# A change to a kernel

A Trainium2 kernel in raw Bass. Each change is traced through the code before it is run; then its result is given, and at the end why.

## The inputs

From the reference program:

~~~python
kernel_name = 'mk_gnn_resnorm_d2_gnn_r32_2d070c'
~~~

The reference program's inputs, by name, type and shape:

~~~text
x: float32 [3125, 64]
src: int32 [53125]
dst: int32 [53125]
edge_attr_3: float32 [53125, 3]
edge_attr_64: float32 [53125, 64]
L0_gnn_W: float32 [8, 64, 64]
L0_gnn_root: float32 [64, 64]
L0_gnn_gamma: float32 [64]
L0_gnn_beta: float32 [64]
L1_gnn_W1: float32 [64, 128]
L1_gnn_b1: float32 [128]
L1_gnn_W2: float32 [128, 64]
L1_gnn_b2: float32 [64]
L1_gnn_bn_gamma: float32 [64]
L1_gnn_bn_beta: float32 [64]
~~~

## The kernel

This version passes the check below. Parts that the changes do not touch are left out, as marked.

~~~python
import math
from contextlib import ExitStack
import concourse.bass as bass
from concourse import mybir
F32 = mybir.dt.float32
I32 = mybir.dt.int32
I16 = mybir.dt.int16
U8 = mybir.dt.uint8
F8 = mybir.dt.float8e4
BF16 = mybir.dt.bfloat16
ALU = mybir.AluOpType
ACT = mybir.ActivationFunctionType
AX = mybir.AxisListType
def gnn_two_layers(nc, x, src, dst, ea3, ea64, wk_d, root_d, gamma0, beta0,
                   w1_d, b1_d, w2_d, b2_d, gamma1, beta1, out):
    P = 128
    N, C = x.shape
# ... lines 18 to 21 left out
    SLOTS = 4
    CH = 8
    T = -(-E // (P * CH * SLOTS)) * CH * SLOTS
    NCH = T // CH
    AHEAD = 2 * SLOTS
    STEP = 2
# ... lines 28 to 31 left out
    ZW = KIN * WIN
# ... lines 33 to 35 left out
    PN = 125
    EVEN = PN // 16 * 16
    NT = N // PN
# ... lines 39 to 45 left out
    REST = E - FULL * P
    BLK = -(-T // P)
    LASTROWS = FULL - (BLK - 1) * P
    TB = T - (BLK - 1) * P
    GROUP = 2
    GWIN = 20
    PAIRS = NT * GWIN
    G = T // GROUP
    GPC = CH // GROUP
    NA = -(-(N + GWIN) // 4) * 4
    MB = 2
    MANY = 3
    KEPT = 4
    FEW_FROM = NCH - 2 * SLOTS
    TURN = MANY * SLOTS
    PAIRS_TURN = MANY
    TPA = 4
    AB = TPA * PN
    NAB = -(-N // AB)
    SPLIT = 3
    OVER_AT = 3
    WARM = 12
    TPP = 2 * TPA
    TAKEN = CH - 1
    TAKE_FROM, TAKE_TO = SLOTS - 1, NCH - 2 * SLOTS + 1
    TAKES = TAKE_TO - TAKE_FROM
    LEAD = 3
    assert (TAKE_TO - 1 - STEP) // STEP + 1 == (NCH - AHEAD) // STEP
# ... lines 74 to 80 stand in the diff
    NOWHERE = -8192.0
    MAGIC = 12582912.0
    EPS = 1e-5
    assert N == PN * NT and NB <= 4 and BLK == 4 and D == 3 and NK == 8 and NAB == 7 and NB * TPP >= NT > (NB - 1) * TPP
    assert NCH // STEP == NT + 1 and GPC == 4 and GPC % MANY == 1 and (FEW_FROM - 1 + GPC - 1) % MANY == 1 and FEW_FROM % STEP == 0
    assert all(N - (T - (FINAL - 2 * (NB - 1 - b)) * CH) * (WIN - 1) >= b * TPB * PN for b in range(1, NB))
    assert N - (T - FINAL * CH) * (WIN - 1) >= NE and 0 < NT - EARLY <= TPB
    assert NCH % SLOTS == 0 and TAKE_TO <= NCH - SLOTS and TAKE_TO * CH * P <= E
    assert 0 <= LASTROWS < TB and P == 2 * C and HID == P and FULL == T - 1 and GPC % MB == 0
    ctx = ExitStack()
    with ctx:
        def sb(name, shape, dt=F32):
            return ctx.enter_context(nc.sbuf_tensor(name, shape, dt))
        def sem(name):
            return ctx.enter_context(nc.semaphore(name))
        adj = sb("adj", [P, NT, NA], U8)
        src_col = sb("src_col", [P, T], I32)
        idx = sb("idx", [P, AHEAD * CH], I32)
        dst_col = sb("dst_col", [P, T])
        rel = sb("rel", [P, T + STEP * CH])
        comb = sb("comb", [P, T + STEP * CH])
        srcp = sb("srcp", [P, T + STEP * CH])
        missed_row = sb("missed_row", [P, 1])
        missed_any = sb("missed_any", [1, 2], I32)
        base_f = sb("base_f", [1, T + 1])
        base = sb("base", [1, T], I32)
        turn = sb("turn", [1, G], I32)
        basis = sb("basis", [P, T + STEP * CH, KIN])
# ... lines 109 to 123 left out
        whot = sb("whot", [P, 2, CH, ZW])
# ... lines 125 to 129 left out
        xs = sb("xs", [P, NT, PARTS * C], BF16)
        late = xs[:, :, :].rearrange("p t c -> p (t c)").bitcast(F32)
# ... lines 132 to 149 left out
        hots = [u[0:PN, N - (2 - b) * (HOTS // 4):N - (1 - b) * (HOTS // 4)].bitcast(F8) for b in range(2)]
        made = z_sb[0:TAKES, :, :, :, :].rearrange("p b t k w -> p (b t k w)")
        src_taken = made[:, HOTS // 4:HOTS // 4 + P].bitcast(I32)
        made = made[:, 0:HOTS // 4].bitcast(U8)
        above = whot[0:TAKES, :, :, :].rearrange("p s t w -> p (s t w)")[:, 0:HOTS // 2].bitcast(I16)
# ... lines 155 to 180 left out
        sq = whot[0:PN, :, :, :].rearrange("p s t w -> p (s t w)")[:, 0:NT * C].rearrange("p (t c) -> p t c", c=C)
# ... lines 182 to 191 left out
        unused = sb("unused", [PN, 1])
# ... lines 193 to 197 left out
        ln_rstd = sb("ln_rstd", [PN, NT])
        over = h.rearrange("p t c -> p (t c)").bitcast(I32)[:, 0:NA // 4]
        over_f = sq.rearrange("p t c -> p (t c)")[:, 0:NA // 4]
        over_row = sb("over_row", [PN, 1])
        fb_idx = sb("fb_idx", [P, 1], I32)
        fb_rel = sb("fb_rel", [P, 2])
        fb_hot = sb("fb_hot", [P, RW])
        fb_whot = rows[:, 1, :, :].rearrange("p t c -> p (t c)")[:, 0:CH * ZW].rearrange(
            "p (t k w) -> p t k w", k=KIN, w=WIN)
        table = basis[0:PN, :, :].rearrange("p t k -> p (t k)").bitcast(BF16)[:, 0:NT * SPLIT * C].rearrange(
            "p (t c) -> p t c", c=SPLIT * C)
        h_c = basis[:, :, :].rearrange("p t k -> p (t k)")[:, 0:NB * AB].rearrange("p (q n) -> p q n", q=NB)
        x1_dram = nc.dram_tensor("x1_scratch", (N, C), F32).ap()
        codes_dram = nc.dram_tensor("codes_scratch", (TAKES, HOTS), U8).ap()
        ps = ctx.enter_context(nc.psum_tensor("ps", [P, 8, 512], F32))
        z_ps, t_ps, m_ps = ps[:, 0:2, :], ps[:, 2:4, :], ps[:, 4:4 + MANY, :]
        taken_ps = ps[:, 7, 0:PARTS * C]
        sum_banks = ps[:, 2:6, :]
        hot = fb_hot[:, :].rearrange("p (t w) -> p t w", w=WIN)
        iota_p = tile_starts[:, 0:WIN]
        missed_ps = ps[0:1, 3, 2 * RW + C:2 * RW + C + 1]
        xt_ps, xroot_ps = ps[0:C, 2, 2 * RW:2 * RW + PN], ps[0:PN, 3, 2 * RW:2 * RW + C]
        pads_set = sem("pads_set")
        src_loaded, dst_loaded, ea3_loaded = sem("src_loaded"), sem("dst_loaded"), sem("ea3_loaded")
        x_loaded, weights_loaded = sem("x_loaded"), sem("weights_loaded")
        late_loaded = sem("late_loaded")
        src_taken_loaded, codes_stored = sem("src_taken_loaded"), sem("codes_stored")
# ... lines 225 to 231 stand in the diff
        ends_f_ready = sem("ends_f_ready")
        SRC, DST = 1, 2
        turned = sem("turned")
        ends_ready, basis_in = sem("ends_ready"), sem("basis_in")
        SRC_COL, BASE_F, BASE, DST_COL = 1, 2, 3, 4
        rel_ready, beyond_ready = sem("rel_ready"), sem("beyond_ready")
        base_spread, missed_ready, missed_summed, flag_ready = (
            sem("base_spread"), sem("missed_ready"), sem("missed_summed"), sem("flag_ready"))
        over_ready, over_summed, over_flag_ready = sem("over_ready"), sem("over_summed"), sem("over_flag_ready")
        xt_turned, xt_ready, xroot_done, xroot_ready = (
            sem("xt_turned"), sem("xt_ready"), sem("xroot_done"), sem("xroot_ready"))
        idx_ready, idx_loaded = sem("idx_ready"), sem("idx_loaded")
        begun = sem("begun")
        gathered = [[sem(f"gathered{s}{half}") for half in "ab"] for s in range(SLOTS)]
# ... lines 246 to 252 stand in the diff
        agg_done, adj_kept = sem("agg_done"), sem("adj_kept")
        fb_ea, fb_z, fb_zsb, fb_done = sem("fb_ea"), sem("fb_z"), sem("fb_zsb"), sem("fb_done")
        fb_fetched = [sem("fb0_fetched"), sem("fb1_fetched")]
        fb_idx_ready = [sem("fb0_idx_ready"), sem("fb1_idx_ready")]
        fb_w, fb_t = [sem("fb0_w"), sem("fb1_w")], [sem("fb0_t"), sem("fb1_t")]
        fb_step, fb_added = [sem("fb0_step"), sem("fb1_step")], [sem("fb0_added"), sem("fb1_added")]
        counts_loaded, early_folded, early_step, early_summed = (
            [sem(f"{n}{e}") for e in range(2)] for n in (
                "counts_loaded", "early_folded", "early_step", "early_summed"))
        mean_ready, early_centred, early_squared, early_sq_summed = (
            [sem(f"{n}{e}") for e in range(2)] for n in (
                "mean_ready", "early_centred", "early_squared", "early_sq_summed"))
        squares_begun = sem("squares_begun")
        fold_ready, counted, folded = sem("fold_ready"), sem("counted"), sem("folded")
        var_known = sem("var_known")
        h_ready = sem("h_ready")
        h_summed = sem("h_summed")
        sq_summed = sem("sq_summed")
        sums_ready = sem("sums_ready")
        squared = sem("squared")
        vars_ready = sem("vars_ready")
        std_ready = sem("std_ready")
        scaled = sem("scaled")
        y_ready, exp_ready = sem("y_ready"), sem("exp_ready")
        relu_added, elu_ready = sem("relu_added"), sem("elu_ready")
        ln_summed = sem("ln_summed")
        ln_sq_summed = [sem("ln_sq_summed0"), sem("ln_sq_summed1")]
# ... lines 280 to 299 left out
        def bank_of(phase, g):
            return g % MB if phase is None else (phase + g) % MANY
# ... lines 302 to 339 left out
        def _(sp):
# ... lines 341 to 352 left out
            load_rows(ea3_rows[:, :, :, :].rearrange("p b e d -> p b (e d)"), ea3, ea3_loaded, D)
            for at in (slice(0, EVEN), slice(EVEN, PN)):
                sp.dma_start(x_raw[at], node_major(x)[at]).then_inc(x_loaded, 16)
            sp.dma_start(x_now[:, :], x[0:PN, :]).then_inc(x_copied, 16)
            sp.dma_start(root[:, :], root_d).then_inc(weights_loaded, 16)
            sp.dma_start(wk[:, :, :], wk_d.rearrange("k i o -> i k o")).then_inc(weights_loaded, 16)
            sp.dma_start(b1[:, :], b1_d.rearrange("(p a) -> p a", a=1)).then_inc(weights_loaded, 16)
            for n, v in enumerate((b2_d, gamma1, beta1)):
                for half in range(2):
                    sp.dma_start(cols[C * half:C * (half + 1), n:n + 1], v.rearrange("(c a) -> c a", a=1)
                                 ).then_inc(cols_loaded, 16)
            def load_ea(c, s):
                sp.wait_ge(z_done, c * 2 + 2)
                sp.dma_start(rows[:, s, :, C:P], ea64_full[:, bass.ds(c * CH, CH), :]).then_inc(ea_loaded[s], 16)
            def load_x(n):
                sp.wait_ge(xt_turned, n)
                sp.sem_inc(begun, 1)
                sp.dma_start(x_now[:, :], x[bass.ds(n * PN, PN), :]).then_inc(x_copied, 16)
            def load_codes(c, par):
                sp.dma_start(codes[par], codes_dram[bass.ds(c - TAKE_FROM, 1), :].to_broadcast([P, HOTS])
                             ).then_inc(codes_loaded[par], 16)
            for s in range(SLOTS):
                load_ea(s, s)
            sp.wait_ge(codes_stored, 16)
            load_codes(TAKE_FROM, TAKE_FROM % 2)
            def load_chunk(i, s, taken_too=True):
                c = i * SLOTS + s
                load_ea(c, s)
# ... lines 381 to 387 stand in the diff
                for s in range(SLOTS):
                    load_chunk(i, s)
            for c in range(TAKE_TO // SLOTS * SLOTS, NCH - SLOTS):
                load_chunk(c // SLOTS, c % SLOTS, taken_too=(c < TAKE_TO))
            def load_counts(e, b):
                ts = bank_tiles(0, b)
                if b >= 2:
                    sp.wait_ge(early_folded[e], b - 1)
                sp.dma_start(cnt_rows[:, :], agg[0:1, 1, ts[0] * PN:(ts[-1] + 1) * PN].rearrange(
                    "o (t p) -> o t p", p=PN)).then_inc(counts_loaded[e], 16)
            sp.wait_ge(added, reached(1) * CH + 2 * CH)
            load_counts(0, 1)
            for s in range(SLOTS - 1):
                load_chunk(NCH // SLOTS - 1, s, taken_too=False)
# ... lines 402 to 408 stand in the diff
            for low in (0, C):
                sp.dma_start(w1[low:low + C, :], w1_d).then_inc(late_loaded, 16)
            sp.dma_start(w2[:, :], w2_d).then_inc(late_loaded, 16)
            for n, v in enumerate((gamma0, beta0)):
                sp.dma_start(vecs[:, n, :], v.rearrange("(a c) -> a c", a=1).to_broadcast([PN, C])
                             ).then_inc(late_loaded, 16)
            sp.wait_ge(z_done, NCH * 2)
            sp.dma_start(rows[0:REST, SLOTS - 1, CH - 1, C:P], ea64[FULL * P:E, :]).then_inc(ea_rest_loaded, 16)
            sp.wait_ge(ea_rest_loaded, 16)
            sp.dma_start(rows[:, SLOTS - 1, 0:CH - 1, C:P], ea64_full[:, FULL - CH + 1:FULL, :]).then_inc(
                ea_loaded[SLOTS - 1], 16)
            sp.wait_ge(added, reached(3) * CH + 2 * CH)
            load_counts(0, 3)
            sp.wait_ge(flag_ready, 1)
            flag = sp.value_load(missed_any[0:1, 0:1], min_val=0, max_val=1 << 30)
            with sp.If(flag > 0):
                sp.wait_ge(agg_done, 1)
                with sp.Fori(0, FULL) as t:
                    sp.wait_ge(fb_added[0], t * NR + 1)
                    sp.dma_start(rows[:, 0, 0, C:P], ea64[bass.ds(t * P, P), :]).then_inc(fb_ea, 16)
                sp.wait_ge(fb_added[0], FULL * NR + 1)
                sp.dma_start(rows[0:REST, 0, 0, C:P], ea64[FULL * P:E, :]).then_inc(fb_ea, 16)
                sp.wait_ge(fb_added[0], T * NR + 1)
                for b in range(1, NB):
                    load_counts(1, b)
            for b in range(NB):
                sp.wait_ge(out_ready, b + 1)
# ... lines 436 to 441 left out
        def _(pool):
# ... lines 443 to 448 left out
            def gather_chunk(r, n, in_step=True, last=False, one_taken=True):
# ... lines 450 to 455 left out
                for t in range(TAKEN if one_taken else CH):
                    if in_step and t % GROUP == 0:
                        pool.wait_ge(m_ready, c * GPC + (t // GROUP + 1 - LEAD * GPC))
# ... lines 459 to 465 left out
            for c in range(SLOTS):
                gather_chunk(0, c, in_step=False, one_taken=(c >= TAKE_FROM))
# ... lines 468 to 491 left out
        def _(pe):
# ... lines 493 to 511 left out
            def turn_x():
                nc.tensor.transpose(xt_ps, x_now[:, :], ident[0:PN, 0:PN]).then_inc(xt_turned, 1)
            def through_root(j):
                pe.wait_ge(xt_ready, j + 1)
                nc.tensor.matmul(xroot_ps, xt[:, :], root[:, :], start=True, stop=True).then_inc(xroot_done, 1)
            ALL = slice(0, CH)
            def count_pairs(c, g, n, par, phase):
                t = g * GROUP + n
                if n == 0:
                    if t % (CH // 2) == 0:
                        pe.wait_ge(oh_ready, c * 2 + (t // (CH // 2) + 1))
                    pe.wait_ge(adj_kept, c * GPC + (g + 1 + KEPT - (MB if phase is None else MANY)))
                return nc.tensor.matmul(m_ps[0:PN, bank_of(phase, g), 0:PAIRS], ohp[:, par, t, :], pair[:, par, t, :],
                                        start=(n == 0), stop=(n == GROUP - 1), skip_group_check=True)
            def carry_over(c, g, par, bank):
                t = g * GROUP + GROUP - 1
                at = pe.value_load(bass.AP(turn, offset=c * GPC + g, ap=[[G, 1], [1, 1]]))
                nc.tensor.matmul(
                    m_ps[0:PN, bank, 0:PAIRS].rearrange("p (j w) -> p j w", w=GWIN)[:, :, 0],
                    ohp[:, par, t, :],
                    bass.AP(pair, offset=at + (par * CH + t) * PAIRS, ap=[[2 * CH * PAIRS, P], [GWIN, NT]]),
                    start=False, stop=True, skip_group_check=True).then_inc(m_ready, 1)
            def sums_of(rows_of, par, first, ts):
                return sum_banks[rows_of, par, first + ts.start * WIN:first + ts.stop * WIN]
            def sum_ea(par, z_of, ts=ALL):
                nc.tensor.matmul(sums_of(slice(C, P), par, RW, ts), ident[:, C:P], z_of[:, ts, NK, :],
                                 start=True, stop=True)
            def through_kernels(par, z_of, ready, ts=ALL):
                for k in range(NK):
                    low = C * (k % 2)
                    last = nc.tensor.matmul(sums_of(slice(low, low + C), par, 0, ts), wk[:, k, :], z_of[0:C, ts, k, :],
                                            start=(k < 2), stop=(k >= NK - 2))
                last.then_inc(ready, 1)
            def count_edges(par, hot_of, ts=ALL):
                return nc.tensor.matmul(sums_of(slice(0, C), par, RW, ts), upper_halves(ones[:, 0:C]),
                                        upper_halves(hot_of)[:, ts, NK * WIN:ZW], start=True, stop=True)
            def take_rows(c, par, t):
                if t == min(SHARES):
                    pe.wait_ge(hots_ready, c - (TAKE_FROM - 1))
                    if not isinstance(c, int) or c > TAKE_FROM:
# ... lines 552 to 561 stand in the diff
                return i * (GATHERED - 16) + (GATHERED - 16 * (s >= TAKE_FROM))
            pe.wait_ge(weights_loaded, 48)
            pe.wait_ge(t_ready, 2)
            count_pairs(0, 0, 0, 0, phase_of(0))
            count_pairs(0, 0, 1, 0, phase_of(0)).then_inc(m_ready, 1)
            def chunk(i, s, phase, next_phase, first=False, turns=True, one_taken=True, takes_next=True,
                      sums_missed=False):
                c, par = i * SLOTS + s, s % 2
                prev, two = 1 - par, i * (SLOTS // STEP) + s // STEP
                for t in range(CH):
                    g, n = t // GROUP, t % GROUP
                    if g + 1 < GPC:
                        count_pairs(c, g + 1, n, par, phase)
                    else:
                        count_pairs(i * SLOTS + (s + 1), 0, n, prev, next_phase)
                    if n == GROUP - 1:
                        carry_over(c, g, par, bank_of(phase, g + 1) if g + 1 < GPC else bank_of(next_phase, 0))
                    half = t // (CH // 2)
                    if takes_next and t in SHARES:
                        take_rows(i * SLOTS + (s + 1), prev, t)
                    if t == 0:
                        pe.wait_ge(ea_loaded[s], i * 16 + 16)
                        pe.wait_ge(whot_ready, c + 1)
                    if t % (CH // 2) == 0:
                        pe.wait_ge(gathered[s][half], second_half(i, c, s) if half else i * GATHERED + GATHERED)
                        pe.wait_ge(zsb_ready, c * 2 + (half + 1))
                    if one_taken and t == TAKEN:
                        pe.wait_ge(taken_kept, c - (TAKE_FROM - 1))
                    at = (t % (CH // 2)) * ZW
                    last = nc.tensor.matmul(z_ps[:, half, at:at + ZW], rows[:, s, t, :], whot[:, par, t, :],
                                            start=True, stop=True)
                    if t % (CH // 2) == CH // 2 - 1:
                        last.then_inc(z_done, 1)
                    if t == CH // 2 - 1 and not first:
                        pe.wait_ge(zsb_ready, c * 2 + 2)
                        if par == 0:
                            pe.wait_ge(xroot_ready, two + 1)
                        else:
                            pe.wait_ge(xt_ready, two + 1)
                        sum_ea(prev, z_sb[:, prev, :, :, :])
                        through_kernels(prev, z_sb[:, prev, :, :, :], t_ready)
# ... lines 603 to 609 stand in the diff
                                     start=True, stop=True).then_inc(missed_summed, 1)
                if turns:
                    if par == 0:
                        turn_x()
                    else:
                        through_root(two)
            def fold_early(e, b):
                ts = bank_tiles(0, b)
                pe.wait_ge(fold_ready, 1)
                if b >= 2:
                    pe.wait_ge(early_summed[e], b - 1)
                if e == 0:
                    pe.wait_ge(added, reached(b) * CH + 2 * CH)
                for k, j in enumerate(ts):
                    nc.tensor.matmul(ps[0:PN, 7, k * C:(k + 1) * C], agg[:, 0, j * PN:(j + 1) * PN], fold[:, :],
                                     start=True, stop=True)
                pe.wait_ge(counts_loaded[e], 16 * b)
                nc.tensor.transpose(ps[0:PN, 7, TPB * C:TPB * C + TPB], cnt_rows[:, :], ident[0:TPB, 0:TPB]
                                    ).then_inc(early_folded[e], 1)
            def sum_early(e):
                pe.wait_ge(early_summed[e], NB - 1)
                for b in range(1, NB):
                    last = nc.tensor.matmul(ps[0:PN, 7, 0:C], ones[0:PN, 0:PN], early_sums[:, b - 1, :],
                                            start=(b == 1), stop=(b == NB - 1))
                last.then_inc(mean_ready[e], 1)
            def begin_squares():
                pe.wait_ge(early_sq_summed[0], NB - 1)
                for b in range(1, NB):
# ... lines 638 to 640 left out
            def last_chunk(i, s):
                c, half_of = i * SLOTS + s, CH // 2
                z_of, hot_of = z_sb[:, 1, :, :, :], whot[:, 1, :, :]
                def products(ts, bank):
                    for t in range(ts.start, ts.stop):
                        at = (t - ts.start) * ZW
                        last = nc.tensor.matmul(z_ps[:, bank, at:at + ZW], rows[:, s, t, :], whot[:, 1, t, :],
# ... lines 648 to 665 left out
                count_edges(1, hot_of, half)
# ... lines 667 to 670 left out
                for n in range(2):
                    ts = slice(half_of + n * STEP, half_of + (n + 1) * STEP)
                    count_edges(2 + n, hot_of, ts)
# ... lines 674 to 681 left out
            for s in range(SLOTS):
                if s == TAKE_FROM - 1:
                    pe.wait_ge(xs_left, 2)
                chunk(0, s, phase_of(s), phase_of(s + 1), first=(s == 0), one_taken=(s >= TAKE_FROM),
                      takes_next=(s >= TAKE_FROM - 1))
# ... lines 687 to 690 left out
            for c in range(SLOTS + TURNS * TURN, NCH - 1):
                chunk(c // SLOTS, c % SLOTS, phase_of(c), phase_of(c + 1), turns=(c < NCH - STEP), one_taken=(c < TAKE_TO),
                      takes_next=(c + 1 < TAKE_TO), sums_missed=(c == FEW_FROM - 3))
# ... lines 694 to 700 left out
            with pe.If(flag > 0):
                pe.wait_ge(agg_done, 1)
                with pe.Fori(0, T) as t:
                    with pe.Fori(0, NR) as r:
# ... lines 705 to 715 left out
                        count_edges(0, fb_whot[:, :, :, :].rearrange("p w k n -> p w (k n)"))
# ... lines 717 to 764 left out
            for b in range(NAB):
# ... lines 766 to 769 left out
                if b == OVER_AT:
                    pe.wait_ge(over_ready, 1)
                    nc.tensor.matmul(ps[0:1, 7, 0:1], missed_row[:, 0:1], ones[:, 0:1], start=True, stop=False)
                    nc.tensor.matmul(ps[0:1, 7, 0:1], over_row[:, 0:1], ones[0:PN, 0:1],
# ... lines 774 to 826 left out
        def _(act):
            with nc.allow_non_contiguous_dma(reason="the first chunk's list of indices"):
                act.dma_start(idx[:, 0:CH], src[0:CH * P].rearrange("(t p) -> p t", p=P)).then_inc(idx_loaded, 16)
            act.dma_start(src_taken, src[TAKE_FROM * CH * P:TAKE_TO * CH * P].rearrange(
# ... lines 831 to 844 left out
            for j in range(NT):
                last = nc.scalar.activation(above[:, j * P:(j + 1) * P], src_taken, ACT.Relu,
                                            bias=tile_starts[0:TAKES, j:j + 1])
            last.then_inc(prepared, 1)
            act.wait_ge(prepared, ABOVE)
            nc.scalar.activation(made, above, ACT.Relu, scale=-1.0, bias=top[0:TAKES, 0:1]).then_inc(prepared, 1)
            act.wait_ge(prepared, CODES)
            act.dma_start(codes_dram, made).then_inc(codes_stored, 16)
            def xs_part(n):
                return xs[0:PN, :, n * C:(n + 1) * C]
# ... lines 855 to 857 left out
            def keep_x(i):
                act.wait_ge(xt_turned, i + 1)
                nc.scalar.copy(xt[:, :], xt_ps).then_inc(xt_ready, 1)
            def make_hots(i, par, piece):
# ... lines 862 to 866 left out
                if piece == len(PIECES) - 1:
                    last.then_inc(hots_ready, 1)
            def keep_xroot(i):
                act.wait_ge(xroot_done, i + 1)
                nc.scalar.copy(xroot[:, bass.ds(i, 1), :].rearrange("p t c -> p (t c)"), xroot_ps
                               ).then_inc(xroot_ready, 1)
            def keep_pairs(c, g, phase):
                start = act.value_load(bass.AP(base, offset=c * CH + g * GROUP, ap=[[T, 1], [1, 1]]))
                act.wait_ge(m_ready, c * GPC + (g + 1))
                act.wait_ge(adj_kept, c * GPC + (g + KEPT))
# ... lines 877 to 892 left out
            def two_chunks(i, phases, first=False, final=False, takes=range(STEP), lays=True):
                for par in range(STEP):
                    c = i * STEP + par
                    for g in range(GPC):
# ... lines 897 to 905 left out
                        elif g == GPC // 2:
# ... lines 907 to 943 left out
            nc.scalar.activation(unused[:, :], eps[0:PN, :], ACT.Sqrt)
# ... lines 945 to 989 left out
            nc.scalar.activation(unused[:, :], eps[0:PN, :], ACT.Sqrt)
# ... lines 991 to 997 left out
            nc.scalar.activation(unused[:, :], eps[0:PN, :], ACT.Sqrt)
# ... lines 999 to 1029 left out
            act.wait_ge(var_ready, 1)
            nc.scalar.activation(std_c[:, :], ps[:, 7, 1:2], ACT.Sqrt, bias=var_eps[:, 0:1]).then_inc(std_c_ready, 1)
            act.wait_ge(shift_ready, 1)
            for q in range(1, NB, 2):
                nc.scalar.activation(by_channel(q), by_channel(q), ACT.Identity, scale=scale_c[0:partitions_of(q), 0:1],
                                     bias=shift_c[0:partitions_of(q), 0:1]).then_inc(scaled_act, 1)
            for k in range(NB + 1):
                if k >= 1:
                    node_std(1, k - 1)
                if k < NB:
                    square(1, k)
                if k >= 1 and len(bank_tiles(1, k - 1)) > TPA:
                    act.wait_ge(ln_rstd_ready[1], k)
                    for j in bank_tiles(1, k - 1)[TPA:]:
                        last = nc.scalar.activation(res[:, j, :], h[:, j, :], ACT.Copy, scale=ln_rstd[:, j:j + 1])
                    last.then_inc(out_act_ready, 1)
        @block.vector
        def _(dve):
            steps = [0]
            def then_wait(instruction):
                steps[0] += 1
                instruction.then_inc(dve_step, 1)
                dve.wait_ge(dve_step, steps[0])
            nc.vector.memset(zero[:, :], 0.0).then_inc(zero_ready, 1)
            nc.vector.memset(src_rows[0:TB, BLK - 1, :], 0).then_inc(pads_set, 1)
            nc.vector.memset(dst_rows[0:TB, BLK - 1, :], int(NOWHERE)).then_inc(pads_set, 1)
            nc.vector.memset(ea3_rows[0:TB, BLK - 1, :, :], 0.0).then_inc(pads_set, 1)
            nc.vector.memset(ones[:, :], 1.0).then_inc(ones_ready, 1)
# ... lines 1058 to 1064 stand in the diff
            nc.vector.tensor_scalar(tile_starts[:, :], iota_i[:, 0:NT], -float(PN), 1.0, ALU.mult, ALU.add
                                    ).then_inc(zero_ready, 1)
            nc.vector.tensor_copy(iota_h[:, :], iota_i[:, 0:PAIRS]).then_inc(zero_ready, 1)
            nc.vector.memset(basis[:, :, NK], 1.0)
            nc.vector.memset(basis[:, T:T + STEP * CH, 0:NK], 0.0)
            nc.vector.memset(comb[:, T:T + STEP * CH], -1.0)
            nc.vector.memset(srcp[:, T:T + STEP * CH], 0.0)
# ... lines 1072 to 1078 stand in the diff
            nc.vector.tensor_copy(src_rows_f[:, 0:BLK - 1, :], src_rows[:, 0:BLK - 1, :])
            nc.vector.tensor_copy(src_rows_f[0:TB, BLK - 1, :], src_rows[0:TB, BLK - 1, :]).then_inc(ends_f_ready, 1)
            dve.wait_ge(dst_loaded, 48)
            nc.vector.tensor_copy(dst_rows_f[:, 0:BLK - 1, :], dst_rows[:, 0:BLK - 1, :])
            nc.vector.tensor_copy(dst_rows_f[0:TB, BLK - 1, :], dst_rows[0:TB, BLK - 1, :]).then_inc(ends_f_ready, 1)
            dve.wait_ge(turned, SRC)
            nc.vector.tensor_copy(srcf[:, :], ps[:, 4, 0:T])
            nc.vector.tensor_copy(src_col[:, 0:T], ps[:, 4, 0:T]).then_inc(ends_ready, 1)
            dve.wait_ge(turned, DST)
            nc.vector.tensor_copy(base_f[0:1, 0:T], ps[0:1, 5, 0:T]).then_inc(ends_ready, 1)
            nc.vector.tensor_copy(base[0:1, 0:T], ps[0:1, 5, 0:T]).then_inc(ends_ready, 1)
            nc.vector.tensor_copy(dst_col[:, :], ps[:, 5, 0:T]).then_inc(ends_ready, 1)
            dve.wait_ge(ends_ready, SRC_COL)
            then_wait(nc.vector.tensor_scalar(srcj[:, :], srcf[:, :], 1.0 / PN, -0.496, ALU.mult, ALU.add))
            then_wait(nc.vector.tensor_scalar(srcj[:, :], srcj[:, :], MAGIC, -MAGIC, ALU.add, ALU.add))
            nc.vector.scalar_tensor_tensor(out=srcp[:, 0:T], in0=srcj[:, :], scalar=-float(PN), in1=srcf[:, :],
                                           op0=ALU.mult, op1=ALU.add)
            dve.wait_ge(ends_ready, BASE_F)
            dve.wait_ge(ends_ready, DST_COL)
            dve.wait_ge(base_spread, 1)
            nc.vector.tensor_tensor(rel[:, 0:T], dst_col[:, :], ps[:, 6, 0:T], ALU.subtract).then_inc(rel_ready, 1)
            then_wait(nc.vector.tensor_tensor(
                in_group.rearrange("p (g n) -> p g n", n=GROUP), dst_col[:, :].rearrange("p (g n) -> p g n", n=GROUP),
                ps[:, 6, 0:T].rearrange("p (g n) -> p g n", n=GROUP)[:, :, 0:1].to_broadcast([P, G, GROUP]),
                ALU.subtract))
            nc.vector.scalar_tensor_tensor(out=comb[:, 0:T], in0=srcj[:, :], scalar=float(GWIN),
                                           in1=in_group[:, :], op0=ALU.mult, op1=ALU.add)
            nc.vector.tensor_tensor(beyond[:, :], dst_col[:, :], ps[:, 4, 0:T], ALU.is_gt).then_inc(beyond_ready, 1)
            then_wait(nc.vector.tensor_tensor(group_steps[0:1, 0:G], base_f[0:1, GROUP:T + 1:GROUP], base_f[0:1, 0:T:GROUP],
                                              ALU.subtract))
            then_wait(nc.vector.tensor_scalar(turn[0:1, :], group_steps[0:1, 0:G], 0.0, float(GWIN - 1), ALU.max, ALU.min))
            for d in range(D):
                dve.wait_ge(turned, DST + d + 1)
                last = nc.vector.tensor_scalar(w_lohi[:, d, :, 1], ps[:, (0, 1, 7)[d], 0:T], 0.0, 1.0,
                                               ALU.max, ALU.min)
            last.then_inc(basis_in, 1)
            dve.wait_ge(basis_in, 1)
            then_wait(nc.vector.tensor_scalar(w_lohi[:, :, :, 0], w_lohi[:, :, :, 1], -1.0, 1.0, ALU.mult, ALU.add))
            for hi in range(2):
                last = nc.vector.tensor_tensor(w_pair[:, :, 2 * hi:2 * hi + 2], w_lohi[:, 0, :, :],
                                               w_lohi[:, 1, :, hi:hi + 1].to_broadcast([P, T, 2]), ALU.mult)
            then_wait(last)
            for hi in range(2):
                last = nc.vector.tensor_tensor(basis[:, 0:T, 4 * hi:4 * hi + 4], w_pair[:, :, :],
                                               w_lohi[:, 2, :, hi:hi + 1].to_broadcast([P, T, 4]), ALU.mult)
            then_wait(last)
            def each(v, n):
                return v.rearrange("p (t a) -> p t a", a=1).to_broadcast([P, v.shape[-1], n])
            def place_edges(c):
# ... lines 1128 to 1135 stand in the diff
                    hot[:, :, :].rearrange("p t (a w) -> p t a w", a=1).to_broadcast([P, CH, KIN, WIN]),
                    basis[:, bass.ds(c * CH, CH), :].rearrange("p t (k a) -> p t k a", a=1
                                                               ).to_broadcast([P, CH, KIN, WIN]),
                    ALU.mult).then_inc(whot_ready, 1)
            def build_pairs(c, par, half):
                for t in range(half * CH // 2, (half + 1) * CH // 2):
                    nc.vector.tensor_scalar(pair[:, par, t, :], iota_h[:, :], comb[:, bass.ds(c * CH + t, 1)], None,
                                            ALU.is_equal)
            def build_node(c, par, t):
                one_hot = nc.vector.tensor_scalar(ohp[:, par, t, :], iota_h[:, 0:PN], srcp[:, bass.ds(c * CH + t, 1)],
                                                  None, ALU.is_equal)
                if t % (CH // 2) == CH // 2 - 1:
                    one_hot.then_inc(oh_ready, 1)
            def starts_of(c, ts):
                return [dve.value_load(bass.AP(base, offset=c * CH + t, ap=[[T, 1], [1, 1]])) for t in ts]
            def add_window(c, par, start, t):
                view = bass.AP(agg, offset=start, ap=[[2 * NPAD, P], [NPAD, 2], [1, WIN]])
                dve.wait_ge(added, c * CH + (t + 2 * CH))
                nc.vector.tensor_tensor(
                    view, view, sum_banks[:, par, 0:2 * RW].rearrange("p (a w) -> p a w", a=2)[:, :, t * WIN:(t + 1) * WIN],
                    ALU.add).then_inc(added, 1)
            def add_windows(c, par, at, ts=range(CH), later=0):
                dve.wait_ge(t_ready, c + (3 + later))
                for t in ts:
                    add_window(c, par, at[t], t)
            dve.wait_ge(agg_cleared, 1)
            nc.vector.memset(adj[0:PN, :, N:NA], 0).then_inc(adj_kept, KEPT)
            dve.wait_ge(zero_ready, 5)
            dve.wait_ge(ends_ready, BASE)
            dve.wait_ge(prepared, CODES)
            then_wait(nc.vector.tensor_copy(iota_p, iota_h[:, 0:WIN]))
            for c in range(STEP):
                for half in range(2):
                    build_pairs(c, c, half)
                    for t in range(half * CH // 2, (half + 1) * CH // 2):
                        build_node(c, c, t)
                place_edges(c)
                build_weights(c, c)
            def xs_part(n):
                return xs[0:PN, :, n * C:(n + 1) * C]
            dve.wait_ge(prepared, XS_HI)
# ... lines 1177 to 1184 stand in the diff
            def two_chunks(i, first=False, takes=True, keeps_flag=False):
                for par in range(STEP):
                    c, after, before = i * STEP + par, i * STEP + (par + STEP), i * STEP + (par - 1)
                    adds = not (first and par == 0)
                    if adds:
                        at = starts_of(before, range(0, 2))
                    dve.wait_ge(m_ready, c * GPC + (GPC // 2 + 1))
                    build_pairs(after, par, 0)
                    if adds:
                        at += starts_of(before, range(2, 4))
                        dve.wait_ge(t_ready, before + 3)
                    if keeps_flag and par == 0:
                        dve.wait_ge(missed_summed, 1)
                        nc.vector.tensor_copy(missed_any[0:1, 0:1], missed_ps).then_inc(flag_ready, 1)
                    for t in range(CH // 2):
                        if adds:
                            add_window(before, 1 - par, at[t], t)
                        build_node(after, par, t)
# ... lines 1203 to 1211 stand in the diff
                    for t in range(CH // 2, CH):
                        if adds:
                            add_window(before, 1 - par, at[t], t)
# ... lines 1215 to 1221 stand in the diff
                then_wait(nc.vector.tensor_scalar(real[:, :], dst_col[:, :], 0.0, None, ALU.is_ge))
                then_wait(nc.vector.scalar_tensor_tensor(out=missed[:, :], in0=rel[:, 0:T], scalar=0.0, in1=real[:, :],
                                                         op0=ALU.is_lt, op1=ALU.mult))
                then_wait(nc.vector.tensor_tensor(missed[:, :], missed[:, :], beyond[:, :], ALU.add))
            steps_of_tiles, steps_of_groups = beyond[0:1, :], real[0:1, 0:G]
            def check_steps():
                nc.vector.tensor_tensor(steps_of_tiles, base_f[0:1, 1:T + 1], base_f[0:1, 0:T], ALU.subtract)
                then_wait(nc.vector.tensor_tensor(steps_of_groups, base_f[0:1, GROUP:T + 1:GROUP], base_f[0:1, 0:T:GROUP],
                                                  ALU.subtract))
                for steps_in, n, bound, op in ((steps_of_tiles, T, 1, ALU.is_lt), (steps_of_tiles, T, WIN - 1, ALU.is_gt),
                                               (steps_of_groups, G, GWIN - 1, ALU.is_gt)):
                    then_wait(nc.vector.scalar_tensor_tensor(out=missed[0:1, 0:n], in0=steps_in, scalar=float(bound),
                                                             in1=missed[0:1, 0:n], op0=op, op1=ALU.add))
            def sum_missed():
                then_wait(nc.vector.tensor_tensor(missed[0:1, 0:1], missed[0:1, 0:1], base_f[0:1, 0:1], ALU.add))
                nc.vector.reduce_sum(missed_row[:, :], missed[:, :], axis=AX.X).then_inc(missed_ready, 1)
            two_chunks(0, first=True, takes=False)
            dve.wait_ge(prepared, XS_MID)
            nc.vector.tensor_tensor(xs_part(2), x_rest, xs_part(1), ALU.subtract).then_inc(xs_left, 1)
            nc.vector.tensor_tensor(fold[:, :], ident[:, 0:C], ident[:, C:P], ALU.add).then_inc(fold_ready, 1)
            def spread(v, layer, b):
                return v.rearrange("p (a c) -> p a c", a=1).to_broadcast([PN, len(bank_tiles(layer, b)), C])
            def per_node(v, layer, b):
                return nodes_of(v, layer, b).rearrange("p (t a) -> p t a", a=1).to_broadcast(
                    [PN, len(bank_tiles(layer, b)), C])
            def begin_early(e, b):
                dve.wait_ge(early_folded[e], b)
# ... lines 1249 to 1479 left out
            nc.vector.reduce_sum(over_row[:, :], over_f[:, :], axis=AX.X).then_inc(over_ready, 1)
# ... lines 1481 to 1569 left out
~~~

## The check

Each version is built for the chip and then run in the instruction-level simulator with its race detector on. The run must end, and the outputs must be finite and agree with the reference within bounds. A version can fail by a data race, a semaphore race, a deadlock, NaN or inf, wrong values, a read of memory that it has not written, or a refusal by the build. The simulator fills memory that was never written with NaN and refuses most reads of bytes that still belong to an earlier tile. The race detector takes semaphore waits and drains, with what follows from them, as order. Queue order serves between TensorE's matmuls and transposes, except in the row-tile case below; on another engine it does not order a compute instruction's write after an earlier compute instruction's read, whatever the distance. It also counts as data races, when nothing orders them, two engines on one PSUM bank and 32-partition quadrant, reads included; two matmuls from different row tiles of one tiling mode into one bank and quadrant; and two Pool instructions in which different Q7 cores both read or both write the same 16 partitions, the cores being counted from each operand's start partition. A wait on an engine's compute instruction covers its earlier compute instructions. Most reads of SBUF or PSUM bytes last written under another tensor's name are refused, padding included.

## Change 1, to the kernel above

~~~diff
--- before.py
+++ after.py
@@ -74,7 +74,7 @@
     PARTS = 3
     HOTS = NT * P
     SHARP = 16384.0
-    SHARES = {t: range(NT * (t - 1) // 6, NT * t // 6) for t in range(1, 7)}
+    SHARES = {t: range(NT * (t - 2) // 4, NT * (t - 1) // 4) for t in range(2, 6)}
     PIECES = (range(0, 7), range(7, 13), range(13, 19), range(19, NT))
     HIGH_BITS = -0x0F0F0F10
     COUNT_SCALE = 512.0
@@ -225,7 +225,7 @@
         prepared = sem("prepared")
         ABOVE, CODES, XS_HI, XS_MID = 1, 2, 3, 4
         codes_loaded = [sem("codes_loaded0"), sem("codes_loaded1")]
-        hots_ready, taken, taken_kept = sem("hots_ready"), sem("taken"), sem("taken_kept")
+        hots_ready, taken_kept = sem("hots_ready"), sem("taken_kept")
         xs_left = sem("xs_left")
         pool_step = sem("pool_step")
         ident_ready, iota_ready, ones_ready = sem("ident_ready"), sem("iota_ready"), sem("ones_ready")
@@ -246,7 +246,6 @@
         ea_loaded = [sem(f"ea_loaded{s}") for s in range(SLOTS)]
         ea_rest_loaded = sem("ea_rest_loaded")
         hot_ready, whot_ready, oh_ready = sem("hot_ready"), sem("whot_ready"), sem("oh_ready")
-        whot_used = sem("whot_used")
         z_done, zsb_ready = sem("z_done"), sem("zsb_ready")
         t_ready, added = sem("t_ready"), sem("added")
         m_ready = sem("m_ready")
@@ -381,7 +380,7 @@
                 if s % STEP == 0:
                     load_x(i * (SLOTS // STEP) + (s // STEP - 1))
                 if taken_too:
-                    sp.wait_ge(taken, c - TAKE_FROM)
+                    sp.wait_ge(m_ready, (c - STEP) * GPC + 1)
                     sp.sem_inc(begun, 1)
                     load_codes(c, s % 2)
             with sp.Fori(1, TAKE_TO // SLOTS) as i:
@@ -402,7 +401,6 @@
                 if s == 1:
                     sp.wait_ge(added, reached(2) * CH + 2 * CH)
                     load_counts(0, 2)
-            sp.wait_ge(taken, TAKES + 1)
             sp.wait_ge(taken_kept, TAKES)
             for at in (slice(0, EVEN), slice(EVEN, PN)):
                 sp.dma_start(x_nm[at], node_major(x)[at]).then_inc(late_loaded, 16)
@@ -552,10 +550,8 @@
                         pe.wait_ge(taken_kept, c - TAKE_FROM)
                     pe.sem_inc(begun, 1)
                 for j in SHARES[t]:
-                    last = nc.tensor.matmul(taken_ps, hots[par][:, j * P:(j + 1) * P], xs[0:PN, j, :],
+                    nc.tensor.matmul(taken_ps, hots[par][:, j * P:(j + 1) * P], xs[0:PN, j, :],
                                             start=(j == 0), stop=(j == NT - 1))
-                if t == max(SHARES):
-                    last.then_inc(taken, 1)
             def second_half(i, c, s):
                 if isinstance(c, int):
                     return sum(16 * (CH // 2 - (TAKE_FROM <= n < TAKE_TO)) for n in range(s, c + 1, SLOTS))
@@ -603,7 +599,7 @@
                 if turns and par == 0:
                     pe.wait_ge(x_copied, two * 16 + 16)
                 pe.wait_ge(added, c * CH + CH)
-                count_edges(par, whot[:, par, :, :]).then_inc(whot_used, 1)
+                count_edges(par, whot[:, par, :, :])
                 if sums_missed:
                     pe.wait_ge(missed_ready, 1)
                     nc.tensor.matmul(missed_ps, missed_row[:, 0:1], ones[:, 0:1],
@@ -1058,7 +1054,7 @@
             nc.vector.memset(eps[:, :], EPS).then_inc(eps_ready, 1)
             nc.vector.memset(base_f[0:1, T:T + 1], float(N))
             nc.vector.memset(fb_rel[:, :], 0.0).then_inc(z_done, 2 * SLOTS)
-            nc.vector.memset(unused[:, :], 0.0).then_inc(taken, 1)
+            nc.vector.memset(unused[:, :], 0.0)
             nc.vector.memset(top[:, :], PN + 1.0).then_inc(zero_ready, 1)
             dve.wait_ge(iota_ready, 2)
             nc.vector.tensor_scalar(own[:, :], own_i[:, :], SHARP, 0.64, ALU.mult, ALU.add).then_inc(zero_ready, 1)
@@ -1072,7 +1068,7 @@
             nc.vector.memset(rel[:, T:T + STEP * CH], -1.0)
             nc.vector.memset(fb_hot[:, :], 0.0).then_inc(added, 2 * CH)
             nc.vector.memset(ln_sq_sum[:, :], 0.0).then_inc(zsb_ready, 2)
-            nc.vector.memset(over_row[:, :], 0.0).then_inc(whot_used, 1)
+            nc.vector.memset(over_row[:, :], 0.0)
             nc.vector.memset(ln_sum[:, :], 0.0).then_inc(xroot_ready, 1)
             nc.vector.memset(t_ps, 0.0).then_inc(t_ready, 2)
             dve.wait_ge(src_loaded, 48)
@@ -1128,8 +1124,12 @@
                 dve.wait_ge(whot_ready, c)
                 nc.vector.tensor_tensor(hot[:, :, :], iota_p.rearrange("p (a w) -> p a w", a=1).to_broadcast([P, CH, WIN]), each(rel[:, bass.ds(c * CH, CH)], WIN), ALU.is_equal
                                         ).then_inc(hot_ready, 1)
-            def build_weights(c, par):
-                dve.wait_ge(whot_used, c)
+            def build_weights(c, par, turned_in=None):
+                if turned_in is not None:
+                    if par == 0:
+                        dve.wait_ge(xt_turned, turned_in)
+                    else:
+                        dve.wait_ge(xroot_done, turned_in)
                 dve.wait_ge(hot_ready, c + 1)
                 nc.vector.tensor_tensor(
                     whot[:, par, :, :].rearrange("p t (k w) -> p t k w", k=KIN),
@@ -1177,8 +1177,8 @@
             nc.vector.scalar_tensor_tensor(out=x_rest, in0=x_raw, scalar=COUNT_SCALE, in1=xs_part(0), op0=ALU.mult,
                                            op1=ALU.subtract).then_inc(xs_left, 1)
             def keep_taken(i, par):
-                c, slot = i * STEP + (par + 1), ((i + par) & 1) * 2 + (1 - par)
-                dve.wait_ge(taken, c - (TAKE_FROM - 2))
+                c, slot = i * STEP + par, ((i + par) & 1) * 2 + (1 - par)
+                dve.wait_ge(m_ready, c * GPC + GPC)
                 nc.vector.tensor_reduce(
                     bass.AP(rows, offset=slot * (CH * P) + TAKEN * P, ap=[[SLOTS * CH * P, P], [1, C]]),
                     taken_ps.rearrange("p (n c) -> p c n", n=PARTS), AX.X, ALU.add).then_inc(taken_kept, 1)
@@ -1203,9 +1203,9 @@
                     place_edges(after)
                     if adds:
                         at += starts_of(before, range(4, 5))
-                    dve.wait_ge(m_ready, c * GPC + (GPC + 1))
                     if takes:
                         keep_taken(i, par)
+                    dve.wait_ge(m_ready, c * GPC + (GPC + 1))
                     build_pairs(after, par, 1)
                     if adds:
                         at += starts_of(before, range(5, 7))
@@ -1215,7 +1215,7 @@
                         build_node(after, par, t)
                         if adds and t == CH // 2:
                             at += starts_of(before, range(7, 8))
-                    build_weights(after, par)
+                    build_weights(after, par, i + 1)
             def check_tiles():
                 dve.wait_ge(rel_ready, 1)
                 dve.wait_ge(beyond_ready, 1)
~~~

### Trace

1. The hunks, in order.
 - `SHARES`: keys 1..6 become 2..5, in quarters of NT.
 - Semaphores `taken` and `whot_used` are dropped.
 - SP `load_chunk`: the wait before `load_codes` becomes `m_ready >= (c - STEP) * GPC + 1`. Buffer: `codes[par]`.
 - SP tail: `taken >= TAKES + 1` goes; `taken_kept >= TAKES` stays before the `x_nm` loads.
 - PE `take_rows`: the last matmul no longer increments. Buffers: `taken_ps` (PSUM bank 7), `hots`, `xs`.
 - PE `chunk`: `count_edges` no longer increments.
 - DVE: the memsets of `unused` and `over_row` lose their increments.
 - DVE `build_weights`: waits on `xt_turned` or `xroot_done` instead of `whot_used`. Buffer: `whot`.
 - DVE `keep_taken`: c becomes the current chunk and the wait becomes `m_ready >= c * GPC + GPC`. Buffers: `taken_ps`, `rows`.
 - DVE `two_chunks`: `keep_taken` moves ahead of the wait for `c * GPC + (GPC + 1)`; `build_weights` receives `i + 1`.

2. Values of `m_ready`. The prologue's `count_pairs(0, 0, 1, 0, phase_of(0)).then_inc(m_ready, 1)` gives 1. Each `carry_over(c, g, ...)` then adds 1, and each call of `chunk` runs g = 0..3 at t = 1, 3, 5, 7. After `carry_over(c, g)` the value is 4c + g + 2. So 4c+3 comes at t = 3, 4c+4 at t = 5 and 4c+5 at t = 7. The passing uses agree: `build_pairs(after, par, 0)` waits for 4c+3, when groups 0 and 1 have been read, and half 1 waits for 4c+5.

3. `load_codes`. Does the new wait cover the reader of the old codes? For c = 5, `codes[1]` held chunk 3. The wait is m_ready >= 13, which is `carry_over(2, 3)` at t = 7 of chunk 2. PE ran `take_rows(3, ...)` in that chunk at t = 2..5, and at t = 2 it waited `hots_ready`, incremented by the last piece of `make_hots`. That ScalarE work is therefore finished before 13. For c = 4, the wait is 9 and `codes[0]` has no earlier taken chunk. In the middle, c = 20 waits 73 = 4·17+5, the end of chunk 17, which took chunk 18. Closed by `pe.wait_ge(hots_ready, c - (TAKE_FROM - 1))`.

4. `build_weights`. It overwrites `whot[:, par]` for chunk c+2; the last reader is `count_edges(par, whot[:, par, :, :])` of chunk c, after the t loop. PE then issues `turn_x()` on even chunks and `through_root(two)` on odd ones. After chunk 0, `xt_turned` is 1; after chunk 1, `xroot_done` is 1; for pair i both reach i+1. The waits ask for i+1, and the turning instruction follows `count_edges` on the PE queue. The Trainium skill's page on TensorE says matmuls start and complete in program order, so the count covers that reader and the earlier z matmuls. The calls during setup pass no `turned_in` and are the first weights written; the `above` alias there is behind `dve.wait_ge(prepared, CODES)`.
 Could it block? `turn_x` of chunk 2i stands behind `added >= c * CH + CH`. With the initial 16 that needs the windows through chunk c-2, which VectorE adds before this point. The old `whot_used` stood at the same place. No cycle appears.

5. Lost increments on memsets. No printed wait names `taken` or `whot_used` after the change. `unused` is next written by ScalarE's Sqrt; the memset of `top` right after it carries `zero_ready`, but ScalarE's early waits are left out, so this point carries no weight. `over_row` is written and rewritten on VectorE with many `then_wait` calls between.

6. `keep_taken`. Slot first: for i = 1, par = 0, slot is (1 & 1)·2 + 1 = 3, which is chunk 3, the next chunk, as before. For i = 1, par = 1 the slot is 0, chunk 4. The target is right.
 Now the source. The reduce reads `taken_ps`, which the next chunk's `take_rows` fills. Does `m_ready >= c * GPC + GPC` stand after the last share? By step 2 that value is met by `carry_over(c, 2)`, at t = 5. The loop body at t = 5 runs in this order:
 `count_pairs(c, g + 1, n, par, phase)`;
 `if n == GROUP - 1: carry_over(...)`;
 `if takes_next and t in SHARES: take_rows(...)`.
 The carry comes before `take_rows` in the same trip. SHARES[5] is `range(NT * 3 // 4, NT)`, a quarter of the tiles and not empty, and holds the `stop` matmul j = NT-1.

7. Concrete case, first taken pair i = 1, par = 0, c = 2. PE chunk 2 issues shares 2, 3 and 4. At t = 5 it issues `carry_over(2, 2)`, which brings `m_ready` to 12, and then the matmuls of share 5 into bank 7. VectorE waits for 12, then reads bank 7. The wait covers what PE issued before the carry, and share 5 is after it. `carry_over(2, 3)` at t = 7, value 13, would be the first carry after the share, but VectorE waits for 13 only after the reduce.

8. Can anything else order it? Before `keep_taken` in that trip VectorE waits on `t_ready >= before + 3`, met at t = 3 of PE chunk c; on `added` and `whot_ready`, its own counts; and on 4c+3. None is a PE increment after share 5. On the PE side, `take_rows` waits only at `t == min(SHARES)`, t = 2, so share 5 does not wait for the reduce either; it does not come after the read by any edge. The z matmul at t = TAKEN waits for `taken_kept` but stands later still. The same hole recurs on every taken chunk, c = 3 in the next trip included.

9. Consequence. The matmuls write bank 7 over all quadrants while VectorE reads it. The Trainium skill's PSUM page gives two engines on one bank and quadrant at once as `PSUM_COLLISION`, with wrong reads, and asks for a semaphore by bank. A reduce that runs early would also miss the last quarter of the tiles, hence wrong rows.

10. SP tail. `taken_kept >= TAKES` now no longer proves the last share's reads of `hots` and `xs` are done, so the later loads lose part of their order through the same hole. What `x_nm` overlays is left out, so this is only secondary.

11. Ranking. The `load_codes` and `build_weights` replacements hold. The fault met first is the unordered pair on `taken_ps`: matmul writes of share 5 against the `tensor_reduce`, present on every schedule in chunk 2. Wrong values would follow, but the race detector sees the access pair first. The forecast is a data race in PSUM bank 7.

Verdict before the run: it fails with a data race (chance of passing: 4 in 100).

### Result

The version failed with a data race.

~~~text
PsumBankConflict: PSUM bank conflict (core 0): DVE READ(ps) and the earlier PE WRITE(ps) both use PSUM bank 7, partitions 0-31, and nothing orders them: the earlier instruction is PE instruction #125 and engine DVE is only synchronized with PE instructions through #118.
Prior Instruction I-1425 :  PE Matmult out=[dt.float32@ps_set+3584:[[4096, 128], [1, 192]]] in=[dt.bfloat16@xs_set+4608:[[4800, 125], [1, 192]], dt.float8e4@u_set+12372:[[12500, 125], [1, 128]]] start_tensor_calc=False stop_tensor_calc=True tile_size=(128, 128) tile_position=(0, 0) 
Current Instruction I-7229 : DVE TensorReduce wait:S[m_ready]>=12 out=[dt.float32@rows_set+3968:[[4096, 128], [1, 64]]] in=[dt.float32@ps_set+3584:[[4096, 128], [1, 64], [64, 3]]] op=AluOpType.add axis=AxisListType.X  update:S[taken_kept]++1
~~~

## Trying a fix

Step 7 found this pair: I-7229 is its `tensor_reduce` waiting `m_ready` >= 12, PE instruction #118 its `carry_over(2, 2)`, and I-1425, #125, the last matmul of share 5. A repair must put every share ahead of that carry. Shares at t = 1 to 4 do so, keeping four shares and the early reduce.

~~~diff
--- before.py
+++ after.py
@@ -75,5 +75,5 @@
     HOTS = NT * P
     SHARP = 16384.0
-    SHARES = {t: range(NT * (t - 2) // 4, NT * (t - 1) // 4) for t in range(2, 6)}
+    SHARES = {t: range(NT * (t - 1) // 4, NT * t // 4) for t in range(1, 5)}
     PIECES = (range(0, 7), range(7, 13), range(13, 19), range(19, NT))
     HIGH_BITS = -0x0F0F0F10
~~~

The stop matmul now stands at t = 4, so the carry at t = 5, value 4c+4, covers all writes of `taken_ps`; the last `taken_kept` again proves the reads of `hots` and `xs` finished. The waits on `hots_ready` and `taken_kept` move to t = 1, where the passing kernel had them, so no new cycle is expected. The remaining risk is a second fault around the dropped semaphores in left-out lines, which the first error could have hidden. Chance of passing: 88 in 100.

The patched version passed the check.

The run passed, so the one changed line cures the fault: the `stop` matmul at t = 4 now precedes the carry that the reduce waits for. It was not run on a chip. The change keeps its four shares, its early reduce and its dropped semaphores; only the placement at t = 2 to 5 is given up, so the first share again meets `hots_ready` at t = 1. The sentence above that a repair must put every share ahead of that carry is too strict. With the shares left at t = 2 to 5, moving `keep_taken` back behind the wait for `c * GPC + (GPC + 1)` would also order the pair, since `carry_over(c, 3)` at t = 7 comes after share 5; that gives up the early reduce and was not run.

## Why change 1 failed

The deciding rule is the check's own: two engines in one PSUM bank and quadrant need an order, and a wait on a compute instruction covers it and its engine's earlier compute instructions, with what they had waited for, but not its engine's later ones. Before the change, the last share's own matmul raised `taken`, on which the reduce waited.

A chip would be open to the fault: the Trainium skill's PSUM page describes `PSUM_COLLISION` and wrong reads, and an early reduce would miss tiles (not run).

The trace in hindsight. The forecast was right, by the true cause; steps 6 and 7 decided it.

One inference is false, the one in step 10 that the later `x_nm` loads lose part of their order. Before those loads SP runs `load_ea` for chunk NCH - 2, whose `sp.wait_ge(z_done, c * 2 + 2)`, with the initial 8, needs the z matmuls through chunk NCH - 6. The last share is issued in chunk NCH - 9, earlier on the PE queue, so its reads of `hots` and `xs` stay covered by `z_done`.

Step 10's premise, that `taken_kept >= TAKES` by itself no longer covers the last share's reads, does follow from the same hole. In the patched version it covers them again. What `x_nm` overlays is left out. Step 5 left ScalarE's early waits open for the same reason.

The failing run does not settle `load_codes` and `build_weights`. The patched version keeps both replacements, so the check accepts them beside the new shares; step 3's and 4's arithmetic agrees with that.

To carry over. When a dedicated semaphore is replaced by a count that another compute instruction on the same engine's queue raises, check that the counted instruction is issued after the last access to be covered, or that another wait covers that access. Where both stand in one trip of a loop, the order of the statements decides.
